# A change to a kernel

A Trainium2 kernel in raw Bass. Each change is traced through the code before it is run; then its result is given, and at the end why.

## The inputs

From the reference program:

~~~python
kernel_name = 'mk_flamingo_gated_d4_seqx_r4_d1a5c8'
~~~

The reference program's inputs, by name, type and shape:

~~~text
x: float32 [2, 1024, 256]
ctx_1024: float32 [2, 64, 256]
fside_BxS2_0: float32 [2, 64]
mask_BxSxS2_ik1: int32 [2, 1024, 64]
g_xattn: float32 [4]
g_ffn: float32 [4]
L0_xattn_Wq: float32 [256, 256]
L0_xattn_Wk: float32 [256, 256]
L0_xattn_Wv: float32 [256, 256]
L0_xattn_Wo: float32 [256, 256]
L0_ffn_Wg: float32 [8, 256]
L0_ffn_W1: float32 [8, 256, 1024]
L0_ffn_b1: float32 [8, 1024]
L0_ffn_W2: float32 [8, 1024, 256]
L0_ffn_b2: float32 [8, 256]
L1_xattn_Wq: float32 [256, 256]
L1_xattn_Wk: float32 [256, 256]
L1_xattn_Wv: float32 [256, 256]
L1_xattn_Wo: float32 [256, 256]
L1_ffn_ln1_w: float32 [256]
L1_ffn_ln2_w: float32 [256]
L1_ffn_Wq: float32 [256, 256]
L1_ffn_bq: float32 [256]
L1_ffn_Wk: float32 [256, 64]
L1_ffn_bk: float32 [64]
L1_ffn_Wv: float32 [256, 64]
L1_ffn_bv: float32 [64]
L1_ffn_qn_w: float32 [16]
L1_ffn_kn_w: float32 [16]
L1_ffn_Wg: float32 [16, 16]
L1_ffn_bg: float32 [16]
L1_ffn_Wo: float32 [256, 256]
L1_ffn_bo: float32 [256]
L1_ffn_Wr: float32 [256, 8]
L1_ffn_br: float32 [8]
L1_ffn_W1: float32 [8, 256, 1024]
L1_ffn_b1: float32 [8, 1024]
L1_ffn_W2: float32 [8, 512, 256]
L1_ffn_b2: float32 [8, 256]
L2_xattn_Wq: float32 [256, 256]
L2_xattn_bq: float32 [256]
L2_xattn_Wk: float32 [256, 256]
L2_xattn_bk: float32 [256]
L2_xattn_Wv: float32 [256, 256]
L2_xattn_bv: float32 [256]
L2_ffn_weight_q: int8 [256, 256]
L2_ffn_weight_scale: float32 [256]
L2_ffn_bias: float32 [256]
L3_xattn_ln_media_w: float32 [256]
L3_xattn_ln_media_b: float32 [256]
L3_xattn_ln_lat_w: float32 [256]
L3_xattn_ln_lat_b: float32 [256]
L3_xattn_Wq: float32 [256, 512]
L3_xattn_Wk: float32 [256, 512]
L3_xattn_Wv: float32 [256, 512]
L3_xattn_Wout: float32 [512, 256]
L3_ffn_gate_w: float32 [16, 256]
L3_ffn_w1: float32 [16, 128, 256]
L3_ffn_w2: float32 [16, 256, 128]
L3_ffn_sfc1: float32 [512, 256]
L3_ffn_sfc2: float32 [512, 256]
L3_ffn_sfc3: float32 [256, 512]
~~~

## The kernel

This version passes the check below. Parts that the changes do not touch are left out, as marked.

~~~python
from contextlib import ExitStack
import numpy as np
import concourse.bass as bass
from concourse import mybir
ALU = mybir.AluOpType
ACT = mybir.ActivationFunctionType
AX = mybir.AxisListType
F32 = mybir.dt.float32
BF16 = mybir.dt.bfloat16
I32 = mybir.dt.int32
U32 = mybir.dt.uint32
I8 = mybir.dt.int8
NT = 16
CAP = 538
# ... lines 15 to 17 left out
NEG = -1e30
# ... lines 19 to 21 left out
    at = 0
# ... lines 23 to 34 left out
class Engine:
    def __init__(self, sem):
        self.sem, self.n, self.queue, self.seen = sem, 0, [], {}
    def wait(self, *marks):
        for m in marks:
# ... lines 40 to 45 left out
            if self.seen.get(sem.name, 0) < v:
                self.seen[sem.name] = v
                self.queue.append(lambda e, sem=sem, v=v: e.wait_ge(sem, v))
    def op(self, fn, *marks):
        self.wait(*marks)
        self.n += 1
        self.queue.append(lambda e: fn(e).then_inc(self.sem, 1))
        return (self.sem, self.n)
# ... lines 54 to 56 left out
    def dma(self, lot, fn, *marks):
        self.wait(*marks)
        lot.n += 16
        self.queue.append(lambda e: fn(e).then_inc(lot.sem, 16))
# ... lines 61 to 69 left out
def bc(ap, axis, n):
    v = ap.unsqueeze(axis)
    shape = list(v.shape)
    shape[axis] = n
    return v.broadcast_to(shape)
def build(nc, d, out):
    with ExitStack() as ctx:
        arena = ctx.enter_context(nc.sbuf_tensor("arena", [128, 53200], F32))
        psum = ctx.enter_context(nc.psum_tensor("psum", [128, 8, 512], F32))
# ... lines 79 to 84 left out
        PE, ACTE, DVE, POOL, SP = (Engine(sem(n)) for n in ("pe", "act", "dve", "pool", "sp"))
# ... lines 86 to 90 left out
        def view(off, *dims):
            n = int(np.prod(dims))
            v = arena[:, off:off + n]
            if len(dims) == 1:
                return v
            names = "abcdef"[:len(dims)]
            return v.rearrange(f"p ({' '.join(names)}) -> p {' '.join(names)}",
                               **{k: s for k, s in zip(names, dims)})
        X = view(0, NT, 256)
        XN = view(4096, NT, 256)
        oXT, oAW, oW, oR, oC = 8192, 12288, 16384, 32768, 49152
        XT = view(oXT, 2, 2048)
# ... lines 103 to 113 left out
        MS = view(oT + 176, NT)
        TG = view(oT + 192, 8)
# ... lines 116 to 121 left out
        ident, ones = cst("ident"), cst("ones")
        bank_free = [None] * 8
        def mm(o, l, r, start, stop):
            return lambda e: e.matmul(o, l, r, start=start, stop=stop, skip_group_check=True)
        def group(items, *marks):
            PE.wait(*marks)
            for f in items[:-1]:
                PE.step(f)
            return PE.op(items[-1])
# ... lines 131 to 145 left out
        for buf, rows in ((xb0, RXA), (xb1, NB1 * 128), (xb3, NB3 * 128)):
# ... lines 147 to 160 left out
        ACTE.wait(t_c)
        PE.wait(t_c)
        POOL.wait(t_c)
# ... lines 164 to 168 left out
        tX = list(t_x)
# ... lines 170 to 173 left out
        def layernorm(src, dst, marks, eps=1e-5, war=None):
# ... lines 175 to 192 left out
        def to_xt(src, marks, banks=(6, 7), cols=None, war=None, dst=XT):
            done = []
            for i in range(NT // 2):
                b = banks[i % len(banks)]
                pt = psum[:, b, :].rearrange("p (t k q) -> p t k q", t=2, k=2)
                fs = []
# ... lines 199 to 206 left out
                else:
                    for k in range(2):
                        m2 = ACTE.op(lambda e, ov=ov, pt=pt, k=k: e.activation(
                            ov[:, :, k, :], pt[:, :, k, :], ACT.Identity, bias=cols[1][:, k:k + 1],
                            scale=cols[0][:, k:k + 1]), m, war)
# ... lines 212 to 216 left out
        xs = lambda t: X[:, t, :]
# ... lines 218 to 222 left out
        MX = view(oR + 7488, 2, 16)
        SMX = view(oR + 7520, 8)
        SSM = view(oR + 7528, 8)
        SRC_ = view(oR + 7536, 8)
        RC = view(oR + 7544, 2, 16)
        def xattn(L, entry):
            gate = TG[:, L:L + 1]
# ... lines 230 to 233 left out
            fs = [mm(kp[:, 128 * o:128 * o + 128], Wt[:, 1, k, 128 * o:128 * o + 128], ctxT[:, k, :], k == 0, k == 1)
# ... lines 235 to 251 left out
            fs = [mm(vp[64 * h:64 * h + 64, b, :], ctxT[:, k, 64 * b:64 * b + 64], Wt[:, 2, k, :], k == 0, k == 1)
# ... lines 253 to 257 left out
            for h in range(2):
                for b in range(2):
                    ov = VP[64 * h:64 * h + 64, b, :, 16 * h:16 * h + 16]
                    iv = vp[64 * h:64 * h + 64, b, :].rearrange("p (q h c) -> p q h c", h=2, c=16)[:, :, h, :]
                    if L == 2:
                        bv = sml("bvb")[64 * h:64 * h + 64, :].rearrange("p (q h c) -> p q h c", h=2, c=16)[:, :, h, :]
                        t_v = DVE.op(lambda e, ov=ov, iv=iv, bv=bv: e.tensor_tensor(ov, iv, bv, ALU.add), m, mo)
                    else:
                        t_v = DVE.op(lambda e, ov=ov, iv=iv: e.tensor_copy(ov, iv), m, mo)
            b_[1] = t_v
            tN = layernorm(xs, xn, tX)
            tT = to_xt(xn, tN)
            t_q = []
            for c in range(4):
                for o in range(2):
# ... lines 273 to 275 left out
                    if L == 2:
                        m = ACTE.op(lambda e, b=b, o=o, c=c: e.activation(
                            qT[:, o, 512 * c:512 * c + 512], psum[:, b, :], ACT.Identity,
                            bias=sml("bqc")[:, o:o + 1]), m, entry)
# ... lines 280 to 284 left out
            ON = view(4096, 2, 256)
            OT = view(4096 + 512, 2, 2, 128)
            marks = {}
            def normalise(t, bank, m):
                pv = psum[:, bank, 0:272].rearrange("p (q n) -> p q n", q=8)
                rc = RC[:, t % 2, :].rearrange("p (q h) -> p q h", h=2)
                m1 = DVE.op(lambda e: e.reciprocal(rc, pv[:, :, 32:34]), m)
                ov = ON[:, t % 2, :].rearrange("p (q h c) -> p q h c", q=8, h=2)
                m2 = DVE.op(lambda e: e.tensor_tensor(
# ... lines 294 to 297 left out
            def tr_o(t, m):
                pt = psum[:, 7, 0:256].rearrange("p (k q) -> p k q", k=2)
# ... lines 300 to 305 left out
            def w_o(t, m, bank=7):
                po = psum[:, bank, 0:256]
# ... lines 308 to 313 left out
            if L == 0:
                ET = view(oR + 8192, 8, 1024)
                for b in range(2):
                    t_e = []
                    for q in range(8):
# ... lines 319 to 322 left out
                        m1 = DVE.op(lambda e, q=q, bk=bk: e.tensor_reduce(
                            SMX[:, q:q + 1], psum[:, bk:bk + 2, :], AX.XY, ALU.max, negate=True), m)
                        m2 = ACTE.op(lambda e, q=q, bk=bk: e.activation(
                            ET[:, q, :].rearrange("p (a n) -> p a n", a=2), psum[:, bk:bk + 2, :], ACT.Exp,
                            bias=SMX[:, q:q + 1], accum_out=SSM[:, q:q + 1]), m1, marks.get(("pv", 7)), entry)
# ... lines 328 to 332 left out
                    tn, to = {}, {}
# ... lines 334 to 345 left out
            S = view(oR + 8192, 2, 1024)
            E = view(oR + 10240, 2, 1024)
            EV = view(oR + 12288, 2, 8, 128)
# ... lines 349 to 356 left out
            tE, tEV, tn, to = {}, {}, {}, {}
            for i in range(NT + 4):
                if i < NT:
# ... lines 360 to 362 left out
                    sv = S[:, t % 2, :].rearrange("p (h l) -> p h l", h=16)
                    add = sml("biasb").rearrange("p (b l) -> p b l", b=2)[:, b, :] if L == 1 else AM[:, t, :]
                    m1 = DVE.op(lambda e, sv=sv, bk=bk, add=add: e.tensor_tensor(
# ... lines 366 to 368 left out
                    m2 = DVE.op(lambda e, sv=sv, t=t: e.tensor_reduce(MX[:, t % 2, :], sv, AX.X, ALU.max), m1)
                    if L == 2:
                        m2 = DVE.op(lambda e, t=t: e.tensor_scalar(MX[:, t % 2, :], MX[:, t % 2, :], NEG * 1e-10, None,
# ... lines 372 to 389 left out
                if 0 <= j < NT:
                    for h in range(2):
                        pt = psum[:, 4 + h, :].rearrange("p (q n) -> p q n", q=4)
# ... lines 393 to 395 left out
                        dst = EV[:, j % 2, 4 * h:4 * h + 4, :]
# ... lines 397 to 409 left out
        def top(Lg, E, K, o, mark):
            LV = Lg
            OH = view(o, E, K * NT)
            EQ = view(o + 512, NT, E)
            ms = []
            M_ = view(o + 1536, 2, NT)
            MI = view(o + 1568, 2, NT)
            dsc = cst("desc")[:, 16 - E:16]
            m = mark
            for k in range(K):
                m1 = DVE.op(lambda e, k=k: e.tensor_reduce(M_[:, k, :], LV, AX.X, ALU.max), m)
                m2 = DVE.op(lambda e, k=k: e.tensor_tensor(EQ, LV, bc(M_[:, k, :], 2, E), ALU.is_equal), m1)
# ... lines 422 to 430 left out
        def ranks(OH, E, KT, o, bank, mark):
# ... lines 432 to 436 left out
            R = psum[:, bank, 0:n]
            m = group([mm(R, cst("tri"), ohf, True, False), mm(R, ones, SC, False, True)], m, bank_free[bank])
            return R.rearrange("p (e k) -> p e k", e=E), SC.rearrange("p (e k) -> p e k", e=E), m
        def blocks(SC, E, KT, NB, o, bank, mark):
# ... lines 441 to 449 left out
            m1 = DVE.op(lambda e: e.tensor_tensor(V1, INC, V0, ALU.subtract), m)
# ... lines 451 to 457 left out
        def pick(R, OH, add, E, KT, o, dst, mark, sum_only=False):
# ... lines 459 to 465 left out
        def scatter(buf, src, idx, k, lot_, marks, bound=None):
# ... lines 467 to 479 left out
        def ffn0(entry):
            gate = TG[:, 4:5]
            o = oR
            tN = layernorm(xs, xn, tX)
            tT = to_xt(xn, tN)
# ... lines 485 to 496 left out
            POS, EO, IDF = view(o + 1376, 32), view(o + 1408, 32), view(o + 16200, 2, 32)
            m1 = pick(R, OH, None, 8, 32, o, POS, mr)
            bank_free[1] = m1
            m2 = DVE.op(lambda e: e.tensor_scalar(EO, MI.rearrange("p a b -> p (a b)"), -float(CAP), 8.0 * CAP,
# ... lines 501 to 523 left out
            POOL.wait(t_is, l_z.all())
# ... lines 525 to 545 left out
            def turn(e_):
                xg, xt = Xg[:, e_ % 2], XgT[:, e_ % 2]
                last = []
                for k in range(2):
                    m = group([lambda e, a=a, k=k: e.transpose(psum[:, k, 128 * a:128 * a + 128],
                                                               xg[:, a, 128 * k:128 * k + 128], ident)
                               for a in range(4)], tg[e_], bank_free[k])
                    if k == 0:
                        m = ACTE.op(lambda e: e.activation(xt[:, 0, 0:512], psum[:, 0, :], ACT.Copy), m,
                                    t_w1.get(e_ - 2))
                    else:
                        m = DVE.op(lambda e: e.tensor_copy(xt[:, 1, 0:512], psum[:, 1, :]), m, t_w1.get(e_ - 2))
                    bank_free[k] = m
                    last.append(m)
                p2 = psum[:, 2, 0:52].rearrange("p (k n) -> p k n", k=2)
                m = group([lambda e, k=k: e.transpose(p2[:, k, :], xg[0:26, 4, 128 * k:128 * k + 128],
                                                      ident[0:26, 0:26]) for k in range(2)], bank_free[2])
                tb[e_] = m
                m = DVE.op(lambda e: e.tensor_copy(xt[:, :, 512:CAP], p2), m)
                bank_free[2] = m
                last.append(m)
                return last
            def up(e_, tx):
                w1 = view(oW + 4096 * (e_ % 4), 2, 1024)
                ms = []
                for f in range(8):
                    bk = 4 + 2 * (f % 2)
                    m = group([mm(psum[:, bk + c, 0:269], w1[:, k, 128 * f:128 * f + 128],
                                  XgT[:, e_ % 2, k, 269 * c:269 * c + 269], k == 0, k == 1)
                               for c in range(2) for k in range(2)], tx, t_w0[e_], bank_free[bk])
                    m2 = ACTE.op(lambda e, f=f, bk=bk: e.activation(
                        HT[:, e_ % 2, f, :].rearrange("p (c n) -> p c n", c=2), psum[:, bk:bk + 2, 0:269], ACT.Gelu,
                        bias=sml("b1c")[:, 8 * e_ + f:8 * e_ + f + 1]), m, t_w2.get(e_ - 2))
                    bank_free[bk] = m2
                    ms.append(m2)
                t_w1[e_] = m
                return ms[-1]
            def down(e_, th):
                w2 = view(oW + 4096 * (e_ % 4) + 2048, 8, 256)
                for a in range(5):
# ... lines 586 to 588 left out
                    m = group([mm(psum[0:n, bk, 0:256], HT[:, e_ % 2, f, 128 * a:128 * a + n], w2[:, f, :], f == 0, f == 7)
# ... lines 590 to 592 left out
                    m2 = DVE.op(lambda e, n=n, bk=bk, s=s: e.tensor_tensor(
                        Y[0:n, s, :], psum[0:n, bk, 0:256], B2[0:n, e_ % 2, :], ALU.add), m, tb2[e_], ty.get(s))
                    bank_free[bk] = m2
                    ty[s] = SP.dma(l_y[s], lambda e, n=n, a=a, s=s: e.dma_start(
                        yb0[CAP * e_ + 128 * a:CAP * e_ + 128 * a + n, :], Y[0:n, s, :]), m2)
                ty["b2", e_] = m2
# ... lines 599 to 604 left out
            tx = turn(0)
            for e_ in range(8):
# ... lines 607 to 609 left out
                if e_ + 1 < 8:
                    tx = turn(e_ + 1)
# ... lines 612 to 616 left out
            tr = {}
            POOL.wait(*[l.all() for l in l_y], t_ig, t_w2[7], ty["b2", 7])
            for t in range(NT):
                for k in range(2):
                    s = (2 * t + k) % 8
                    mg = gather(yb0, IG, NT * k + t, G[:, s, :], lg[s], tr.get(2 * t + k - 8))
                    tX[t] = tr[2 * t + k] = DVE.op(lambda e, t=t, k=k, s=s: e.scalar_tensor_tensor(
                        out=xs(t), in0=G[:, s, :], scalar=W12[:, k, t:t + 1], in1=xs(t), op0=ALU.mult, op1=ALU.add),
                        mg, t_w, tX[t])
            return [t_w2[4 + c] for c in range(4)]
        def ffn1(entry):
            gate = TG[:, 5:6]
            o = oR
            oA = oAW + 2048
# ... lines 631 to 643 left out
            m = DVE.op(lambda e: e.tensor_reduce(NBD, KW, AX.X, ALU.max, apply_absolute_value=True), m)
            t_nb = DVE.op(lambda e: e.tensor_scalar(NBD, NBD, -16.0, None, ALU.mult), m)
            QT = view(oW, 16384).bitcast(BF16).rearrange("p (h n) -> p h n", h=16)
            KT = view(o + 12288, 4096).bitcast(BF16).rearrange("p (h n) -> p h n", h=4)
            VX = view(o + 10752, NT, 4, 17)
            PT = view(o + 4608, 3, 4, 512)
            QKV = view(o, 2, 384)
            T1, T2 = view(o + 768, 2, 320), view(o + 1408, 2, 320)
# ... lines 652 to 655 left out
            t_vo = POOL.op(lambda e: e.memset(view(o + 10752, 1104), 0.0), entry)
            t_vo = POOL.op(lambda e: e.memset(VX[:, :, :, 16:17], 1.0), t_vo)
            va = lambda t, r: view(o + 10752 + 68 * t + 17 * r, 32)
            tN = layernorm(xs, xn, tX)
            t_rs = [None] * NT
            sq_mark = {}
            for g in range(4):
                for t in range(4 * g, 4 * g + 4):
                    m = sq_mark[t] = ACTE.op(lambda e, t=t: e.activation(SQ[:, 3 + t % 2, 0:256], xn(t), ACT.Square,
                                                                         accum_out=MS[:, t:t + 1]), tN[t], entry,
                                             sq_mark.get(t - 2))
                m = rstd(g, 1.0 / 256, 1e-6, m, MS, RS2)
                t_rs[4 * g:4 * g + 4] = [m] * 4
            tT = to_xt(xn, tN)
            st = {}
            t_qt = {}
            def mul_rope(t):
                s, b = t % 2, t % 2
                m = group([mm(psum[:, b, 0:384], XT[:, k, 128 * t:128 * t + 128], WQ[:, k, :], k == 0, k == 1)
                           for k in range(2)], tT[t], t_wqs, bank_free[b])
                m = DVE.op(lambda e: e.scalar_tensor_tensor(
                    out=QKV[:, s, :], in0=psum[:, b, 0:384], scalar=RS2[:, t:t + 1], in1=sml("bqkv"),
                    op0=ALU.mult, op1=ALU.add), m, t_rs[t], st.get(("t", t - 2)), entry)
                bank_free[b] = m
                x8 = QKV[:, s, 0:320].rearrange("p (h c) -> p h c", c=8)
                cs = cst("cos").rearrange("p (t c) -> p t c", c=8)[:, t % 8, :]
                sn = cst("sin").rearrange("p (t c) -> p t c", c=8)[:, t % 8, :]
# ... lines 683 to 690 stand in the diff
                s = t % 4
# ... lines 692 to 698 stand in the diff
                st["sq", t] = ACTE.op(lambda e: e.activation(SQ[:, t % 5, :], RO[:, s, :], ACT.Square), m,
                                      st.get(("l", t - 5)), sq_mark[NT - 1])
            def mean_sq(t):
                s = t % 4
                m = DVE.op(lambda e: e.tensor_reduce(MSH[:, s, :], SQ[:, t % 5, :].rearrange("p (h c) -> p h c", c=16),
                                                     AX.X, ALU.add), st["sq", t], st.get(("rs", t - 4)))
                st["ms", t] = m
                m = POOL.op(lambda e: e.tensor_scalar(RSH[:, s, :], MSH[:, s, :], 1.0 / 16, 1e-6, ALU.mult, ALU.add),
                            m, st.get(("qn", t - 4)))
                st["rs", t] = POOL.op(lambda e: e.tensor_tensor(
                    RSH[:, s, :], RSH[:, s, :], cst("nhalf")[:, 0:1].broadcast_to([128, 20]), ALU.pow), m)
            def parts(t):
                r3 = RO[:, t % 4, :].rearrange("p (h c) -> p h c", c=16)
                l3 = SQ[:, t % 5, :].rearrange("p (h c) -> p h c", c=16)
                m3 = PM[:, t % 2, :].rearrange("p (h c) -> p h c", c=16)
                return r3, l3, m3, QP[:, t % 3, 0:16], QP[:, t % 3, 16:20]
            def high(t):
                r3, l3, m3, qq, kk = parts(t)
                w = st.get(("tr", t - 3))
                m = DVE.op(lambda e: e.tensor_tensor(r3, r3, bc(RSH[:, t % 4, :], 2, 16), ALU.mult), st["rs", t])
                st["qn", t] = m
                st["h", t] = ACTE.op(lambda e: e.activation(qq[:, :, 0:3, :], bc(r3[:, 0:16, :], 2, 3), ACT.Copy), m, w)
                m = DVE.op(lambda e: e.tensor_tensor(r3[:, 16:20, :], r3[:, 16:20, :], bc(KW, 1, 4), ALU.mult), m, t_kw)
                st["kh", t] = DVE.op(lambda e: e.tensor_copy(kk[:, :, 0:4:3, :], bc(r3[:, 16:20, :], 2, 2)), m, w)
                st["kh2", t] = DVE.op(lambda e: e.tensor_copy(kk[:, :, 5, :], r3[:, 16:20, :]))
            def middle(t):
# ... lines 725 to 729 left out
                st["r1", t] = m
                m = DVE.op(lambda e: e.tensor_copy(m3, l3), m, st.get(("pm", t - 2)), st.get(("l", t - 2)))
                st["m", t] = m
                st["pm", t] = ACTE.op(lambda e: e.activation(qq[:, :, 3:5, :], bc(m3[:, 0:16, :], 2, 2), ACT.Copy), m)
            def low(t):
                r3, l3, m3, qq, kk = parts(t)
                DVE.op(lambda e: e.tensor_copy(kk[:, :, 1:5:3, :], bc(m3[:, 16:20, :], 2, 2)), st["m", t])
# ... lines 737 to 748 left out
                st["tr", t] = m
                ma = ACTE.op(lambda e: e.activation(QT[0:96, :, 128 * t:128 * t + 128], pq, ACT.Copy), m, entry)
                mb = DVE.op(lambda e: e.tensor_copy(KT[0:96, :, 128 * t:128 * t + 128], pk), m, entry)
# ... lines 752 to 759 left out
            proj = [st["tr", z], st["l", z], st["pm", z], st["t", z], st["ro", z]]
            GOT = [view(oXT, 2, 2048), view(o, 2, 2048)]
            OE = view(o + 4096, 512)
# ... lines 763 to 766 left out
            def score(u):
# ... lines 768 to 772 left out
                for h in range(2):
                    bk = 2 * (pair[0] % 3)
                    pair[0] += 1
                    m = group([mm(psum[:, bk + r, 0:n], KT[0:96, 2 * h + r, 1024 * b + 128 * kt:1024 * b + 128 * kt + 128],
                                  QT[0:96, 4 * (2 * h + r) + j, 1024 * b + q0:1024 * b + q0 + n], True, True)
                               for r in range(2)],
                              *[t_qt[8 * b + i] for i in range(8)], bank_free[bk], bank_free[bk + 1])
                    m = ACTE.op(lambda e, h=h, bk=bk: e.activation(PT[:, s, 2 * h:2 * h + 2, 0:n], psum[:, bk:bk + 2, 0:n],
                                                                   ACT.Exp, bias=NBD[:, 0:1]),
                                m, t_nb, pv_done.get(u - 3), proj)
                    bank_free[bk] = bank_free[bk + 1] = m
                    if kt >= 4 * qc:
                        m = POOL.op(lambda e, h=h: e.tensor_tensor(
                            PT[:, s, 2 * h:2 * h + 2, 0:128], PT[:, s, 2 * h:2 * h + 2, 0:128],
                            bc(cst("caus"), 1, 2), ALU.mult), m)
                    me.append(m)
                pe_exp[u] = me
            def value(u):
                b, j, qc, kt = units[u]
                q0 = max(512 * qc, 128 * kt)
                n = 512 * (qc + 1) - q0
                c = 8 * b + 2 * j + qc
                ob = 6 + c % 2
                end = kt == 4 * qc + 3
                pv_done[u] = group([mm(psum[32 * r:32 * r + 32, ob, q0 - 512 * qc:512], va(8 * b + kt, r),
                                       PT[:, u % 3, r, 0:n], kt == 0, end) for r in range(4)],
                                   pe_exp[u], bank_free[ob] if kt == 0 else None)
                if end:
                    m = DVE.op(lambda e: e.tensor_copy(OE, psum[:, ob, :]), pv_done[u], proj, mk_.get(("g", c - 1)))
                    later[u + 4] = lambda: spread(c, m)
            def spread(c, m):
# ... lines 804 to 806 left out
                m = group([mm(psum[:, ob, :], cst("sel"), OE, True, True)], m)
                m = DVE.op(lambda e: e.reciprocal(gv, psum[:, ob, :]), m, proj)
                m = mk_["n", c] = DVE.op(lambda e: e.tensor_tensor(gv, OE, gv, ALU.mult), m)
                later[now[0] + 2] = lambda: gating(c, m, gv)
            def gating(c, m, gv):
                ob = 6 + c % 2
                m = group([mm(psum[:, ob, :], WG, gv, True, True)], m, t_wq)
                m = bank_free[ob] = ACTE.op(lambda e: e.activation(OE, psum[:, ob, :], ACT.Exp, bias=NBG, scale=-1.0),
                                            m, t_nbg)
                m = DVE.op(lambda e: e.tensor_scalar(OE, OE, 1e30, 1.0, ALU.min, ALU.add), m)
                m = DVE.op(lambda e: e.reciprocal(OE, OE), m)
                m = mk_["g", c] = DVE.op(lambda e: e.tensor_tensor(gv, gv, OE, ALU.mult), m)
# ... lines 819 to 821 left out
            for u in range(len(units) + 8):
# ... lines 823 to 827 left out
                if 2 <= u <= len(units) + 1:
                    value(u - 2)
# ... lines 830 to 865 left out
            tT = to_xt(lambda t: H2[:, t, :], tH)
# ... lines 867 to 889 left out
            POOL.wait(t_sl, l_z.all())
# ... lines 891 to 893 left out
            XGT, XG = view(q + 3072, 2, 2, 128), view(q + 3584, 2, 256)
# ... lines 895 to 902 left out
            def turn(j):
                m = group([lambda e, k=k: e.transpose(psum[:, 0, 128 * k:128 * k + 128],
                                                      XG[:, j % 2, 128 * k:128 * k + 128], ident) for k in range(2)],
                          tg[j], bank_free[0])
                tt[j] = m
                for k in range(2):
                    m2 = ACTE.op(lambda e, k=k: e.activation(XGT[:, j % 2, k, :], psum[:, 0, 128 * k:128 * k + 128],
                                                             ACT.Copy, scale=sml("ln2c")[:, k:k + 1]), m, tu.get(j - 2),
                                 l_s.all())
                bank_free[0] = m2
                tx[j] = m2
            def up(j):
# ... lines 915 to 919 left out
                fs = []
                for c in range(2):
                    fs.append(lambda e, c=c: e.matmul(
# ... lines 923 to 925 left out
                    for k in range(2):
                        fs.append(lambda e, c=c, k=k: e.matmul(
# ... lines 928 to 931 left out
                tu[j] = group(fs)
                m = ACTE.op(lambda e: e.activation(SG[:, j % 2, :], psum[:, bk + 1, :], ACT.Sigmoid), tu[j], tac.get(j - 2),
# ... lines 934 to 938 left out
            def down(j):
                m = group([lambda e, f=f: e.transpose(psum[:, 5, 128 * f:128 * f + 128],
                                                      AC[:, j % 2, 128 * f:128 * f + 128], ident) for f in range(4)],
# ... lines 942 to 947 left out
                fs = [lambda e: e.matmul(psum[:, bk, 0:256], onb[0:3, :],
                                         B2R[:, bass.ds(regs[j], 1), :].rearrange("p e n -> p (e n)"),
                                         start=True, stop=False, skip_group_check=True)]
                for f in range(4):
                    fs.append(lambda e, f=f: e.matmul(
# ... lines 953 to 955 left out
                tyo[j] = group(fs, m, t_w2, bank_free[bk])
                m = ACTE.op(lambda e: e.activation(Y[:, j % 2, :], psum[:, bk, 0:256], ACT.Copy), tyo[j], ty.get(j - 2),
# ... lines 958 to 962 left out
            turn(0)
            for j in range(NB1 + 1):
                if j < NB1:
                    up(j)
                if j + 1 < NB1:
                    turn(j + 1)
# ... lines 969 to 975 left out
            tr = {}
            POOL.wait(*[l.all() for l in l_y], tu[NB1 - 1])
            for t in range(NT):
                s = t % 8
                mg = gather(yb1, SLI, t, G[:, s, :], lg[s], tr.get(t - 8))
                m = DVE.op(lambda e, t=t, s=s: e.tensor_tensor(G[:, s, :], G[:, s, :], xn(t), ALU.add), mg, tb_[t])
                tX[t] = tr[t] = DVE.op(lambda e, t=t, s=s: e.scalar_tensor_tensor(
                    out=xs(t), in0=G[:, s, :], scalar=gate, in1=xs(t), op0=ALU.mult, op1=ALU.add), m)
        def ffn2(entry):
            gate = TG[:, 6:7]
# ... lines 986 to 993 left out
            V = view(o + 2048, 2, 256)
            MAG = 12582912.0
            tN = layernorm(xs, xn, tX)
            st = {}
            for t in range(NT + 1):
                if t < NT:
                    s = t % 2
                    c = slice(t, t + 1)
                    m = DVE.op(lambda e, t=t, c=c: e.tensor_reduce(AMX[:, c], xn(t), AX.X, ALU.max,
                                                                   apply_absolute_value=True), tN[t], entry)
                    m = DVE.op(lambda e, c=c: e.tensor_scalar(XSC[:, c], AMX[:, c], 1e-6, 1.0 / 127, ALU.max, ALU.mult), m)
                    m = DVE.op(lambda e, c=c: e.reciprocal(INV[:, c], XSC[:, c]), m)
# ... lines 1006 to 1016 left out
                    m = ACTE.op(lambda e, s=s, pb=pb: e.activation(QTT[:, s, :, :].rearrange("p k n -> p (k n)"), pb,
                                                                   ACT.Copy), m, st.get(("m", t - 2)), entry)
                    bank_free[s] = m
                    st["q", t] = m
                j = t - 1
                if j >= 0:
                    s = j % 2
                    po = psum[:, 2 + s, 0:256]
                    m = group([mm(po, QTT[:, s, k, :], WB[:, k, :], k == 0, k == 1) for k in range(2)],
                              st["q", j], t_wb, bank_free[2 + s])
                    st["m", j] = m
                    m = DVE.op(lambda e, j=j, s=s, po=po: e.scalar_tensor_tensor(
                        out=V[:, s, :], in0=po, scalar=XSC[:, j:j + 1], in1=sml("wsb"), op0=ALU.mult, op1=ALU.mult),
                        m, st.get(("x", j - 2)))
                    bank_free[2 + s] = m
                    m = POOL.op(lambda e, s=s: e.tensor_tensor(V[:, s, :], V[:, s, :], sml("q8b"), ALU.add), m)
                    st["x", j] = tX[j] = DVE.op(lambda e, j=j, s=s: e.scalar_tensor_tensor(
                        out=xs(j), in0=V[:, s, :], scalar=gate, in1=xs(j), op0=ALU.mult, op1=ALU.add), m)
        def xattn3(entry):
            gate = TG[:, 3:4]
            o = oR
            WQ, WK, WV = view(oW, 2, 512), view(oW + 1024, 2, 512), view(oW + 2048, 2, 512)
# ... lines 1039 to 1051 stand in the diff
            m = DVE.op(lambda e: e.bn_aggr(MV[:, 0, :], ST[:, 0, :]), m)
            m = rstd(0, 1.0, 1e-5, m, MV[:, :, 1], RS)
            m = DVE.op(lambda e: e.tensor_scalar(CN, CN, MV[:, 0, 0:1], RS[:, 0:1], ALU.subtract, ALU.mult), m)
            m = group([lambda e, k=k: e.transpose(psum[:, 0, 128 * k:128 * k + 128], CN[:, 128 * k:128 * k + 128], ident)
                       for k in range(2)], m, bank_free[0])
            for k in range(2):
                t_ct = ACTE.op(lambda e, k=k: e.activation(CT[:, k, :], psum[:, 0, 128 * k:128 * k + 128], ACT.Identity,
                                                           bias=sml("mbc")[:, k:k + 1], scale=sml("mwc")[:, k:k + 1]),
                               m, entry)
            bank_free[0] = t_ct
            tN = layernorm(xs, xn, tX)
            tN = layernorm(xn, xn, tN)
            tT = to_xt(xn, tN, cols=(sml("lwc"), sml("lbc")))
            marks = {}
            ring = [0]
            side = [0]
            def evac(dst, src, *ms):
                side[0] += 1
                if side[0] % 2:
                    return ACTE.op(lambda e: e.activation(dst, src, ACT.Copy), *ms)
                return DVE.op(lambda e: e.tensor_copy(dst, src), *ms)
            for b in range(2):
                prev = marks.get("pv_all")
                t_q, t_k, t_v = [], [], []
                def project(fs, dst, n_rows, n, lst, *ms):
                    bk = ring[0] % 6
                    ring[0] += 1
                    m = group([f(psum[0:n_rows, bk, 0:n]) for f in fs], *ms, bank_free[bk])
                    bank_free[bk] = evac(dst, psum[0:n_rows, bk, 0:n], m, prev, entry)
                    lst.append(bank_free[bk])
                tm = [tT[8 * b + i] for i in range(8)]
                for w, dst, lst in ((WQ, QT, t_q), (WK, KT, t_k)):
                    for c in range(2):
                        for h in range(4):
                            project([lambda p, k=k, w=w, h=h, c=c: mm(
                                p, w[:, k, 128 * h:128 * h + 128],
                                XT[:, k, 1024 * b + 512 * c:1024 * b + 512 * c + 512], k == 0, k == 1) for k in range(2)],
                                dst[:, h, 512 * c:512 * c + 512], 128, 512, lst, t_w3a, tm)
                for h in range(4):
                    project([lambda p, k=k, h=h: mm(p, WK[:, k, 128 * h:128 * h + 128], CT[:, k, 64 * b:64 * b + 64],
                                                    k == 0, k == 1) for k in range(2)],
                            KT[:, h, 1024:1088], 128, 64, t_k, t_ct)
                for i in range(8):
                    project([lambda p, k=k, i=i: mm(p, XT[:, k, 1024 * b + 128 * i:1024 * b + 128 * i + 128], WV[:, k, :],
                                                    k == 0, k == 1) for k in range(2)], V[:, i, :], 128, 512, t_v)
# ... lines 1097 to 1178 stand in the diff
            w1 = view(oW + 4096, 16, 2, 128)
            w2 = view(oW + 8192, 16, 256)
            F1, F2 = view(oW + 12288, 2, 512), view(oW + 13312, 2, 512)
            F3 = view(oW + 14336, 4, 256)
            tN = layernorm(xs, xn, tX)
            tT = to_xt(xn, tN)
            PL, m = logits(XT, tT, sml("wg3"), 16, 0)
            HS = view(o, 4, 2048)
            w = o + 8192
            Lg = view(w + 3200, NT, 16)
            m = DVE.op(lambda e: e.tensor_copy(Lg, PL), m, entry)
            bank_free[0] = m
            OH, M_, MI, m = top(Lg, 16, 2, w, m)
            GW = view(oT + 378, 16)
            W12 = view(w + 3456, 2, NT)
            m1 = DVE.op(lambda e: e.tensor_tensor(GW, M_[:, 1, :], M_[:, 0, :], ALU.subtract), m)
            m1 = ACTE.op(lambda e: e.activation(GW, GW, ACT.Exp), m1)
            R, SC, mr = ranks(OH, 16, 32, w, 1, m)
            m2 = DVE.op(lambda e: e.tensor_scalar(W12[:, 0, :], GW, 1.0, None, ALU.add), m1)
            m2 = DVE.op(lambda e: e.reciprocal(W12[:, 0, :], W12[:, 0, :]), m2)
            m2 = DVE.op(lambda e: e.tensor_scalar(W12[:, 0, :], W12[:, 0, :], gate, None, ALU.mult), m2)
            t_w = DVE.op(lambda e: e.tensor_tensor(W12[:, 1, :], W12[:, 0, :], GW, ALU.mult), m2)
# ... lines 1201 to 1206 left out
            POOL.wait(t_sl, l_z.all())
# ... lines 1208 to 1213 left out
            for c in range(4):
                for f in range(4):
                    b1, b2 = 2 * (n % 2) + 2, 2 * (n % 2) + 3
                    s = n % 2
                    m1 = group([mm(psum[:, b1, :], F1[:, k, 128 * f:128 * f + 128], XT[:, k, 512 * c:512 * c + 512],
                                   k == 0, k == 1) for k in range(2)], t_w3b, tT[4 * c], tT[4 * c + 3], bank_free[b1])
                    m2 = group([mm(psum[:, b2, :], F2[:, k, 128 * f:128 * f + 128], XT[:, k, 512 * c:512 * c + 512],
                                   k == 0, k == 1) for k in range(2)], bank_free[b2])
                    sv = S1[:, s, :]
                    hv = HS[:, f, 512 * c:512 * c + 512]
                    m = ACTE.op(lambda e, sv=sv, b1=b1: e.activation(sv, psum[:, b1, :], ACT.Sigmoid), m1,
                                st.get(n - 2), entry)
                    m = DVE.op(lambda e, sv=sv, b1=b1: e.tensor_tensor(sv, psum[:, b1, :], sv, ALU.mult), m)
                    bank_free[b1] = m
                    m = DVE.op(lambda e, sv=sv, b2=b2, hv=hv: e.tensor_tensor(hv, psum[:, b2, :], sv, ALU.mult), m, m2,
# ... lines 1229 to 1233 left out
                for t in range(4 * c, 4 * c + 4):
                    bk = 6 + t % 2
                    m = group([mm(psum[:, bk, 0:256], HS[:, f, 128 * t:128 * t + 128], F3[:, f, :], f == 0, f == 3)
                               for f in range(4)], t_hs[c], bank_free[bk])
                    tX[t] = bank_free[bk] = DVE.op(lambda e, t=t, bk=bk: e.scalar_tensor_tensor(
                        out=xs(t), in0=psum[:, bk, 0:256], scalar=gate, in1=xs(t), op0=ALU.mult, op1=ALU.add), m)
            q = w + 4624
            XG, XGT, H, HTT = view(q, 3, 256), view(q + 768, 2, 2, 128), view(q + 1280, 2, 128), view(q + 1536, 2, 128)
# ... lines 1242 to 1249 left out
            def turn(j):
                bk = j % 2
                m = group([lambda e, k=k: e.transpose(psum[:, bk, 128 * k:128 * k + 128],
                                                      XG[:, j % 3, 128 * k:128 * k + 128], ident) for k in range(2)],
                          tg[j], bank_free[bk])
                tt[j] = m
                bank_free[bk] = tx[j] = ACTE.op(lambda e: e.activation(
                    XGT[:, j % 2, :, :].rearrange("p k n -> p (k n)"), psum[:, bk, 0:256], ACT.Copy),
                    m, tu.get(j - 2), entry)
            def up(j):
# ... lines 1260 to 1268 left out
                m = ACTE.op(lambda e: e.activation(SGM[:, j % 2, :], psum[:, bk, 0:128], ACT.Sigmoid), tu[j],
# ... lines 1270 to 1272 left out
            def down(j):
                bk = 4 + j % 2
                m = group([lambda e: e.transpose(psum[:, bk, 0:128], H[:, j % 2, :], ident)], th[j], bank_free[bk])
# ... lines 1276 to 1279 left out
            def last(j):
# ... lines 1281 to 1285 left out
                bank_free[bk] = m = ACTE.op(lambda e: e.activation(Y[:, j % 3, :], psum[:, bk, 0:256], ACT.Copy),
# ... lines 1287 to 1290 left out
            turn(0)
            for j in range(NB3 + 2):
                if j < NB3:
                    up(j)
                if j + 1 < NB3:
                    turn(j + 1)
# ... lines 1297 to 1300 left out
                if 2 <= j:
                    last(j - 2)
            G = view(oXT, 8, 256)
            lg = [lot("lgg") for _ in range(8)]
            tr = {}
            POOL.wait(*[l.all() for l in l_y], t_w)
# ... lines 1307 to 1386 left out
def lay_out(i):
    f = lambda n: np.asarray(i[n])
    tok = lambda a: np.ascontiguousarray(a.reshape(16, 128, -1).transpose(1, 0, 2))
    rows = lambda a, k: np.ascontiguousarray(a.reshape(k, 128, -1).transpose(1, 0, 2))
# ... lines 1391 to 1425 left out
        at, n = SML[name]
# ... lines 1427 to 1468 left out
~~~

## The check

Each version is built for the chip and then run in the instruction-level simulator with its race detector on. The run must end, and the outputs must be finite and agree with the reference within bounds. A version can fail by a data race, a semaphore race, a deadlock, NaN or inf, wrong values, a read of memory that it has not written, or a refusal by the build. The simulator fills memory that was never written with NaN and refuses most reads of bytes that still belong to an earlier tile.

## Change 1, to the kernel above

~~~diff
--- before.py
+++ after.py
@@ -683,8 +683,9 @@
                 w = st.get(("ro", t - 2))
                 m1 = POOL.op(lambda e: e.tensor_tensor(T1[:, s, :].rearrange("p (h c) -> p h c", c=8), x8,
                                                        bc(cs, 1, 40), ALU.mult), m, w)
-                POOL.op(lambda e: e.tensor_tensor(T2[:, s, :].rearrange("p (h c) -> p h c", c=8), x8,
-                                                  bc(sn, 1, 40), ALU.mult), m, w)
+                m2 = DVE.op(lambda e: e.tensor_tensor(T2[:, s, :].rearrange("p (h c) -> p h c", c=8), x8,
+                                                      bc(sn, 1, 40), ALU.mult), m, w)
+                st["t2", t] = m2
                 st["t", t] = POOL.op(lambda e: e.tensor_copy(
                     VX[:, t, :, 0:16], QKV[:, s, 320:384].rearrange("p (v c) -> p v c", v=4)), m, t_vo)
             def add_rope(t):
@@ -692,7 +693,7 @@
                 r4 = RO[:, s, :].rearrange("p (h a c) -> p h a c", a=2, c=8)
                 a4 = T1[:, t % 2, :].rearrange("p (h a c) -> p h a c", a=2, c=8)
                 b4 = T2[:, t % 2, :].rearrange("p (h a c) -> p h a c", a=2, c=8)
-                w = [st["t", t], st.get(("h", t - 4)), st.get(("r1", t - 4))]
+                w = [st["t", t], st["t2", t], st.get(("h", t - 4)), st.get(("r1", t - 4))]
                 DVE.op(lambda e: e.tensor_tensor(r4[:, :, 0, :], a4[:, :, 0, :], b4[:, :, 1, :], ALU.subtract), w)
                 m = DVE.op(lambda e: e.tensor_tensor(r4[:, :, 1, :], a4[:, :, 1, :], b4[:, :, 0, :], ALU.add))
                 st["ro", t] = m
@@ -1039,13 +1040,14 @@
             WO3 = view(oW + 3072, 4, 256)
             QT, KT = view(o, 4, 1024), view(o + 4096, 4, 1088)
             V = view(o + 8448, 9, 512)
-            P = view(o + 13056, 2, 1088)
-            CT = view(o + 15232, 2, 128)
-            CN = view(o + 15488, 256)
-            NM, SM, RI = view(o + 15744, 2, 8), view(o + 15760, 2, 8), view(o + 15776, 2, 8)
-            PTT = view(oAW, 2, 9, 128)
-            ON = view(oAW + 2304, 2, 512)
+            PTT = [view(o + 13056, 9, 128), view(o + 14208, 9, 128), view(oAW, 9, 128), view(oAW + 1152, 9, 128)]
+            CT, CN = view(o + 15360, 2, 128), view(o + 15616, 256)
+            OE, ON = view(oAW + 2304, 512), view(oAW + 2816, 512)
             OTT = view(oAW + 3328, 4, 128)
+            MXC, NM, SM, SC_ = (view(oAW + 3840 + 16 * i, 2, 8) for i in range(4))
+            RI, N8 = view(oAW + 3904, 2, 8), view(oAW + 3920, 1)
+            P, CS = view(4096, 3, 1088), view(4096 + 3264, 512)
+            t_n8 = POOL.op(lambda e: e.memset(N8, -0.125), entry)
             l_cx = lot("lcx")
             m = SP.dma(l_cx, lambda e: e.dma_start(CN, d["ctx"]), entry)
             m = DVE.op(lambda e: e.bn_stats(ST[:, 0, :], CN), m)
@@ -1097,82 +1099,118 @@
                 project([lambda p, k=k: mm(p, CT[:, k, 64 * b:64 * b + 64], WV[:, k, :], k == 0, k == 1)
                          for k in range(2)], V[0:64, 8, :], 64, 512, t_v)
                 units = [(t, h) for t in range(8) for h in range(8)]
+                turns = [0]
+                def context(t):
+                    m = group([mm(psum[:, 7, 64 * h:64 * h + 64],
+                                  QT[64 * (h % 2):64 * (h % 2) + 64, h // 2, 128 * t:128 * t + 128],
+                                  KT[64 * (h % 2):64 * (h % 2) + 64, h // 2, 1024:1088], True, True) for h in range(8)],
+                              t_q, t_k, bank_free[7])
+                    m1 = DVE.op(lambda e: e.tensor_reduce(
+                        MXC[:, t % 2, :], psum[:, 7, :].rearrange("p (h l) -> p h l", h=8), AX.X, ALU.max),
+                        m, marks.get(("nm", 8 * t - 9)), entry)
+                    marks["cs", t] = ACTE.op(lambda e: e.activation(CS, psum[:, 7, :], ACT.Copy),
+                                             m, m1, marks.get(("e", 8 * t - 1)), tT[15])
+                    bank_free[7] = marks["cs", t]
                 def score(u):
                     t, h = units[u]
-                    bk = 3 * (h % 2)
+                    bk = 2 * (u % 2)
                     r0 = 64 * (h % 2)
-                    m = group([mm(psum[:, bk + c, 0:n], QT[r0:r0 + 64, h // 2, 128 * t:128 * t + 128],
-                                  KT[r0:r0 + 64, h // 2, 512 * c:512 * c + n], True, True)
-                               for c, n in ((0, 512), (1, 512), (2, 64))], t_q, t_k,
-                              bank_free[bk], bank_free[bk + 1], bank_free[bk + 2])
-                    sv = psum[:, bk:bk + 3, :].rearrange("p a n -> p (a n)")[:, 0:1088]
-                    m1 = DVE.op(lambda e: e.tensor_reduce(NM[:, t % 2, h:h + 1], sv, AX.X, ALU.max, negate=True), m, entry)
-                    m1 = POOL.op(lambda e: e.tensor_scalar(NM[:, t % 2, h:h + 1], NM[:, t % 2, h:h + 1], 0.125, None,
-                                                           ALU.mult), m1)
-                    m2 = ACTE.op(lambda e: e.activation(P[:, u % 2, :], sv, ACT.Exp, bias=NM[:, t % 2, h:h + 1],
-                                                        scale=0.125, accum_out=SM[:, t % 2, h:h + 1]),
-                                 m1, marks.get(("tr", b, u - 2)), entry, prev)
-                    for c in range(3):
-                        bank_free[bk + c] = m2
-                    marks["e", b, u] = m2
+                    m = group([mm(psum[:, bk + c, :], QT[r0:r0 + 64, h // 2, 128 * t:128 * t + 128],
+                                  KT[r0:r0 + 64, h // 2, 512 * c:512 * c + 512], True, True) for c in range(2)],
+                              t_q, t_k, bank_free[bk], bank_free[bk + 1])
+                    sv = psum[:, bk:bk + 2, :].rearrange("p a n -> p (a n)")
+                    nm = NM[:, t % 2, h:h + 1]
+                    m1 = DVE.op(lambda e: e.tensor_reduce(nm, sv, AX.X, ALU.max), m, marks.get(("e", u - 16)), entry)
+                    m1 = DVE.op(lambda e: e.scalar_tensor_tensor(out=nm, in0=nm, scalar=MXC[:, t % 2, h:h + 1], in1=N8,
+                                                                 op0=ALU.max, op1=ALU.mult), m1, t_n8, marks["cs", t])
+                    marks["nm", u] = m1
+                    w = [marks.get(("tr", u - 3)), marks.get(("ri", t - 2)), entry, prev, tT[15]]
+                    m2 = ACTE.op(lambda e: e.activation(P[:, u % 3, 0:1024], sv, ACT.Exp, bias=nm,
+                                                        scale=0.125, accum_out=SM[:, t % 2, h:h + 1]), m1, w)
+                    bank_free[bk] = bank_free[bk + 1] = m2
+                    marks["e", u] = ACTE.op(lambda e: e.activation(
+                        P[:, u % 3, 1024:1088], CS[:, 64 * h:64 * h + 64], ACT.Exp, bias=nm, scale=0.125,
+                        accum_out=SC_[:, t % 2, h:h + 1]), marks["cs", t])
                 def turn(u):
                     ms = []
                     for g, (i0, i1) in enumerate(((0, 4), (4, 8), (8, 9))):
-                        bk = 6
+                        bk = 4 + turns[0] % 2
+                        turns[0] += 1
                         rows = 128 if g < 2 else 64
                         m = group([lambda e, i=i, bk=bk, i0=i0, rows=rows: e.transpose(
                             psum[0:rows, bk, 128 * (i - i0):128 * (i - i0) + 128],
-                            P[:, u % 2, 128 * i:128 * i + rows], ident) for i in range(i0, i1)],
-                            marks["e", b, u], bank_free[bk])
-                        dst = PTT[0:rows, u % 2, i0:i1, :].rearrange("p i n -> p (i n)")
+                            P[:, u % 3, 128 * i:128 * i + rows], ident) for i in range(i0, i1)],
+                            marks["e", u], bank_free[bk])
+                        dst = PTT[u % 4][0:rows, i0:i1, :].rearrange("p i n -> p (i n)")
                         src = psum[0:rows, bk, 0:128 * (i1 - i0)]
-                        bank_free[bk] = evac(dst, src, m, marks.get(("pv", b, u - 2)), entry, prev)
-                        ms.append(bank_free[bk])
-                    marks["tr", b, u] = m
-                    marks["pt", b, u] = ms
+                        w = [m, marks.get(("pv", u - 4)), entry, prev]
+                        if g == 0:
+                            m2 = ACTE.op(lambda e, dst=dst, src=src: e.activation(dst, src, ACT.Copy), w)
+                        else:
+                            m2 = DVE.op(lambda e, dst=dst, src=src: e.tensor_copy(dst, src), w)
+                        bank_free[bk] = m2
+                        ms.append(m2)
+                    marks["tr", u] = m
+                    marks["pt", u] = ms
                 def value(u):
                     t, h = units[u]
-                    po = psum[:, 7, 64 * h:64 * h + 64]
-                    m = group([mm(po, PTT[0:(128 if i < 8 else 64), u % 2, i, :],
-                                  V[0:(128 if i < 8 else 64), i, 64 * h:64 * h + 64], i == 0, i == 8) for i in range(9)],
-                              marks["pt", b, u], t_v, bank_free[7])
-                    marks["pv", b, u] = m
-                    marks["pv_all"] = m
-                    if h == 7:
-                        s = t % 2
-                        m1 = DVE.op(lambda e: e.reciprocal(RI[:, s, :], SM[:, s, :]), m)
-                        m1 = DVE.op(lambda e: e.tensor_tensor(
-                            ON[:, s, :].rearrange("p (h c) -> p h c", h=8),
-                            psum[:, 7, :].rearrange("p (h c) -> p h c", h=8), bc(RI[:, s, :], 2, 64), ALU.mult),
-                            m1, marks.get(("to", t - 2)))
-                        bank_free[7] = m1
-                        marks["on", t] = m1
-                def out_t(t):
-                    m = group([lambda e, k=k: e.transpose(psum[:, 6, 128 * k:128 * k + 128],
-                                                          ON[:, t % 2, 128 * k:128 * k + 128], ident) for k in range(4)],
-                              marks["on", t], bank_free[6])
-                    marks["to", t] = m
-                    m = ACTE.op(lambda e: e.activation(OTT.rearrange("p k n -> p (k n)"), psum[:, 6, :], ACT.Copy),
-                                m, marks.get("wo"))
-                    bank_free[6] = m
-                    m = group([mm(psum[:, 6, 0:256], OTT[:, k, :], WO3[:, k, :], k == 0, k == 3) for k in range(4)], m)
+                    fs = []
+                    for i in range(9):
+                        k = 128 if i < 8 else 64
+                        for a in range(2):
+                            fs.append(mm(psum[64 * a:64 * a + 64, 6, 64 * h:64 * h + 128],
+                                         V[0:k, i, 64 * (h + a):64 * (h + a) + 64], PTT[(u + a) % 4][0:k, i, :],
+                                         i == 0, i == 8))
+                    m = group(fs, marks["pt", u], marks["pt", u + 1], t_v, bank_free[6] if h == 0 else None)
+                    marks["pv", u] = marks["pv", u + 1] = marks["pv_all"] = m
+                    if h == 6:
+                        m1 = DVE.op(lambda e: e.tensor_copy(OE, psum[:, 6, :]), m, marks.get(("t1", t - 1)), entry)
+                        bank_free[6] = marks["oe", t] = m1
+                        ri = RI[:, t % 2, :]
+                        m1 = DVE.op(lambda e: e.tensor_tensor(ri, SM[:, t % 2, :], SC_[:, t % 2, :], ALU.add),
+                                    marks["e", 8 * t + 7], marks.get(("on", t - 2)), entry)
+                        marks["ri", t] = DVE.op(lambda e: e.reciprocal(ri, ri), m1)
+                def out_1(t):
+                    m = group([lambda e, k=k: e.transpose(psum[:, 7, 128 * k:128 * k + 128],
+                                                          OE[:, 128 * k:128 * k + 128], ident) for k in range(4)],
+                              marks["oe", t], bank_free[7])
+                    marks["t1", t] = m
+                    bank_free[7] = marks["on", t] = DVE.op(lambda e: e.tensor_tensor(
+                        ON.rearrange("p (h c) -> p h c", h=8), psum[:, 7, :].rearrange("p (h c) -> p h c", h=8),
+                        bc(RI[:, t % 2, :], 2, 64), ALU.mult), m, marks["ri", t], marks.get(("t2", t - 1)), entry)
+                def out_2(t):
+                    m = group([lambda e, k=k: e.transpose(psum[:, 7, 128 * k:128 * k + 128],
+                                                          ON[:, 128 * k:128 * k + 128], ident) for k in range(4)],
+                              marks["on", t], bank_free[7])
+                    marks["t2", t] = m
+                    bank_free[7] = marks["ott", t] = ACTE.op(lambda e: e.activation(
+                        OTT.rearrange("p k n -> p (k n)"), psum[:, 7, :], ACT.Copy), m, marks.get("wo"), entry)
+                def out_3(t):
+                    m = group([mm(psum[:, 7, 0:256], OTT[:, k, :], WO3[:, k, :], k == 0, k == 3) for k in range(4)],
+                              marks["ott", t], bank_free[7])
                     marks["wo"] = m
                     g = 8 * b + t
-                    tX[g] = DVE.op(lambda e: e.scalar_tensor_tensor(out=xs(g), in0=psum[:, 6, 0:256], scalar=gate,
-                                                                    in1=xs(g), op0=ALU.mult, op1=ALU.add), m)
-                    bank_free[6] = tX[g]
+                    bank_free[7] = tX[g] = DVE.op(lambda e: e.scalar_tensor_tensor(
+                        out=xs(g), in0=psum[:, 7, 0:256], scalar=gate, in1=xs(g), op0=ALU.mult, op1=ALU.add), m)
                 n = len(units)
-                for u in range(n + 3):
+                context(0)
+                for u in range(n + 8):
                     if u < n:
                         score(u)
-                    if 1 <= u <= n:
-                        turn(u - 1)
+                        if u % 8 == 7 and u + 1 < n:
+                            context(u // 8 + 1)
                     if 2 <= u <= n + 1:
-                        value(u - 2)
-                    if u >= 10 and (u - 10) % 8 == 0:
-                        out_t((u - 10) // 8)
-                marks = {"pv_all": marks["pv_all"], "wo": marks["wo"],
-                         ("to", -2): marks["to", 6], ("to", -1): marks["to", 7]}
+                        turn(u - 2)
+                    if u >= 4 and u % 2 == 0 and u - 4 < n:
+                        value(u - 4)
+                    if u >= 11 and (u - 11) // 8 < 8:
+                        f = {0: out_1, 1: out_2, 2: out_3}.get((u - 11) % 8)
+                        if f:
+                            f((u - 11) // 8)
+                last = 7
+                marks = {"pv_all": marks["pv_all"], "wo": marks["wo"], ("t1", -1): marks["t1", last],
+                         ("t2", -1): marks["t2", last], ("on", -1): marks["on", last], ("on", -2): marks["on", last],
+                         ("ri", -1): marks["ri", last], ("ri", -2): marks["ri", last]}
         def ffn3(entry):
             gate = TG[:, 7:8]
             o = oR
~~~

### Trace

1. Hunks in order.
 - Hunk 1 (`mul_rope`): the product into `T2` moves from POOL to DVE, with new mark `st["t2", t]`.
 - Hunk 2 (`add_rope`): `w` gains `st["t2", t]`.
 - Hunk 3 (`xattn3` layout): four `PTT` slots; `CT` and `CN` moved; `OE`, one `ON`, `MXC`, `SC_`, `N8` added; `P` gets three slots at arena column 4096 and `CS` follows it; there is a POOL memset of `N8`.
 - Hunk 4 (attention body): `context` is new on bank 7; scores use banks 0-3, `turn` banks 4-5, `value` bank 6 with transposed output, `out_1/2/3` bank 7; the marks lose their `b` key and are rebuilt per `b`.

2. Hunk 1. The DVE op reads `x8` (QKV slot s) and waits on `m`, the DVE write of QKV, so the same-engine read-after-write carries a semaphore. `T2[s]` was last read by `add_rope(t-2)` on DVE, and `w = st.get(("ro", t - 2))` covers that. Can QKV slot s be overwritten at t+2 under a reader? POOL's readers end with `st["t", t]`, which the write waits on. DVE's own reader, the `T2` product, is awaited through `st["t2", t]` in `add_rope(t)`, which DVE runs before that write. The operands are plain SBUF. Later reuse of `view(o, 2, 2048)` waits on `proj`, which holds `st["ro", z]`, and that lies behind the `T2` reads.

3. Layout. The PTT slots are o+13056..14208, o+14208..15360, oAW..+1152 and +1152..2304. `CT` is o+15360..15616 and `CN` 15616..15872, below o+16384 = oC. In oAW: OE 2304..2816, ON 2816..3328, OTT 3328..3840, four small arrays 3840..3904, RI ..3920, N8 at 3920; the region ends at 4096. `V` ends at o+8448+4608 = 13056. No overlap. The makeup of `entry` is left out.

4. `P` covers 4096..7360 and `CS` 7360..7872, inside XN (4096..8192). Could XN still be in use? `to_xt` reads XN through PE transposes, and both first writers wait on `tT[15]`, the evacuation after the last transposes. Afterwards the projections read XT at 8192, not XN.

5. At the far end, ffn3's layernorm writes XN tile 0 while `tX[0]` is an old mark from b=0. DVE's queue, however, first contains `out_3(7)`, which waits on the PE output product issued after every transpose of `P`. The last ACT op, the OTT copy, waits on `t2`, also after them. Layernorm's body is left out; its printed inputs on DVE already come behind that point.

6. Softmax. `context(t)` writes 8 x 64 = 512 columns, and DVE takes the maximum into `MXC`. The ACT copy waits on `m1`, so the two readers do not meet in bank 7. Score: `nm = max(nm, MXC) * N8`, with N8 = -0.125 and a [128,1] view; that is the correct bias for `scale=0.125`. It waits on `m1`, `t_n8` and `marks["cs", t]`, the last of which follows the MXC reduction. The second exp reads CS after waiting for `cs`, and its bias was already awaited by the first exp. SM + SC_ gives the whole sum over 1088 keys.

7. Reuse of the small arrays. NM at u=16 waits `("e", 0)`. MXC at t=2 waits `("nm", 7)`, the last unit of t=0. CS at t=1 waits `("e", 7)`, issued by `score(7)` just before `context(1)`. SM and SC_ at t=2 wait `("ri", 0)`, issued at u=10, before u=16. RI at t waits `("on", t-2)`. All are issued before they are asked for.

8. `P` and `PTT`. `score(3)` runs at u=3 and waits `("tr", 0)`, made at u=2. `turn(4)` runs at u=6 and waits `("pv", 0)`, made at u=4; `turn(5)` waits `("pv", 1)`, set by the same call. `value(0)` at u=4 needs `pt` 0 and 1, from u=2 and u=3. At the end, `turn(63)` is at u=65 and `value(62)` at u=66. `out_1/2/3(7)` come at 67, 68, 69, within the range to 71.

9. `value` geometry. lhsT is V with 64 columns, so there are 64 output partitions at 64a; rhs is PTT with 128 columns. The output is `psum[64a:64a+64, 6, 64h:64h+128]` for h = 0, 2, 4, 6, which fills all 512 columns. Does interleaving two open groups clear partial sums? `start` clears over bank x the 32-partition quadrants written, and a=0 and a=1 occupy different quadrants; the Trainium skill's PSUM page calls such groups independent. Earlier head pairs lose bits, not data. Block k of `OE`, transposed, gives [query, 64a+c] for head 2k+a, which is exactly what `ON` expects.

10. The last key chunk uses columns 1024:1088 of `P`, and rows 0:64 in `PTT[...][0:64, 8]` and `V[0:64, 8]`. All are written, and the unwritten upper halves are never read.

11. Bank 7 order: `context(t+1)` at u=8t+7, then `out_1` at 8t+11, `out_2` 8t+12, `out_3` 8t+13, then `context(t+2)` at 8t+15. Each replaces `bank_free[7]` and the next waits on it. Bank 6 is released by the `OE` copy at h==6, and the next h==0 waits for it. Banks 4/5 alternate through `turns`, with `bank_free` between users.

12. `context` raises a sharper question. Even heads use rows 0-63 of the array and odd heads rows 64-127, and all eight products write all partitions of bank 7 with nothing between them. The skill's PSUM page says different row tiles may not write one bank at the same time, and reports collision errors on the chip. This is a real hardware hazard. The columns are disjoint and each product is a single start-and-stop matmul on one in-order PE queue, so the values are right where execution is serial. The TensorE page states that matmuls start and complete in program order, but that does not exclude overlap. Whether the simulator models row-tile overlap cannot be read from the code.

13. Passage from b=0 to b=1. `prev = marks.get("pv_all")` is PE's last value group, behind all scores and transposes, so QT, KT, V, P and PTT are safe. NM: DVE already waited on `("e", 63)` for `ri`. OE, ON, RI, SM and SC_ use the carried `t1`, `t2`, `on` and `ri` keys. CS has only ACT readers, and the new copy into it waits on the PE products of `context(0)`, which lie behind `turn(63)`'s wait on `("e", 63)`. `marks["wo"]` guards OTT.

14. Deadlock: every mark is a tuple returned by an op already queued, so the queues follow one common issue order and no cycle can form. The lists `w` contain `entry`; how `wait` unpacks a list is left out.

15. Weighing. Buffers, slots, banks and values all close. The riskiest new access in the other parts is `P` over XN, closed by `tT[15]` going in and by the queue order behind `out_3(7)` coming out. The one open place is the row-tile sharing of bank 7 in `context`, which would surface as a bank conflict if the simulator models it. With PE taken as one in-order stream, the version is expected to pass.

Verdict before the run: it passes the check (chance of passing: 70 in 100).

### Result

The version failed with a data race.

~~~text
PsumBankConflict: PSUM bank conflict (core 0): PE WRITE(psum) and the earlier PE WRITE(psum) both use PSUM bank 7, partitions 0-31, and nothing orders them: the earlier instruction is PE instruction #3629 and engine PE is only synchronized with PE instructions through #3616. PSUM collision: two Tensor Engine matmuls from different row tiles (stationary operands at SBUF partitions 0 and 64, tiling mode 64x128) write the same PSUM bank quadrant (partitions 0-127 and 0-127) without ordering. The PE array runs different row tiles of one tiling mode concurrently; on trn2 this is NRT error 1004 (PSUM_COLLISION) at 4 or more fp32 columns per matmul and silently wrong sums at 1-2 columns.
Prior Instruction I-6560 :  PE Matmult out=[dt.float32@psum_set+3584:[[4096, 128], [1, 64]]] in=[dt.float32@arena_set+37888:[[53200, 64], [1, 64]], dt.float32@arena_set+32768:[[53200, 64], [1, 128]]] start_tensor_calc=True stop_tensor_calc=True tile_size=(64, 128) tile_position=(0, 0) 
Current Instruction I-6561 :  PE Matmult out=[dt.float32@psum_set+3648:[[4096, 128], [1, 64]]] in=[dt.float32@arena_set+3442688:[[53200, 64], [1, 64]], dt.float32@arena_set+3437568:[[53200, 64], [1, 128]]] start_tensor_calc=True stop_tensor_calc=True tile_size=(64, 128) tile_position=(64, 0) 
~~~

## Trying a fix

Step 12 found this fault: I-6560, operands at partition 0, and I-6561, operands at partition 64, are heads 0 and 1 of `context(0)` in bank 7. A repair must put a completed PE mark between the row tiles; grouping heads by parity needs one.

~~~diff
--- before.py
+++ after.py
@@ -1102,8 +1102,10 @@
                 turns = [0]
                 def context(t):
-                    m = group([mm(psum[:, 7, 64 * h:64 * h + 64],
-                                  QT[64 * (h % 2):64 * (h % 2) + 64, h // 2, 128 * t:128 * t + 128],
-                                  KT[64 * (h % 2):64 * (h % 2) + 64, h // 2, 1024:1088], True, True) for h in range(8)],
-                              t_q, t_k, bank_free[7])
+                    m = bank_free[7]
+                    for r in range(2):
+                        m = group([mm(psum[:, 7, 64 * h:64 * h + 64],
+                                      QT[64 * r:64 * r + 64, h // 2, 128 * t:128 * t + 128],
+                                      KT[64 * r:64 * r + 64, h // 2, 1024:1088], True, True) for h in range(r, 8, 2)],
+                                  t_q, t_k, m)
                     m1 = DVE.op(lambda e: e.tensor_reduce(
                         MXC[:, t % 2, :], psum[:, 7, :].rearrange("p (h l) -> p h l", h=8), AX.X, ALU.max),
~~~

The second group waits on the mark of the last even head, so the odd row tile starts after the even one has completed, and the maximum waits for both. Columns stay 64h, so values are unchanged. `score` keeps each parity in its own bank pair, and `value` uses only row tiles that start at 0. The risks are `Engine.wait`, partly left out, treating a PE mark on PE differently, and a later fault hidden by this one. The first is unlikely. Chance of passing: 82 in 100.

The patched version passed the check.

The run confirms that one wait between the even and the odd heads is enough for the check; the patched version was not run on a chip. The patch cures the fault and gives up the overlap of the two row tiles inside `context`. The text before the patch says that a repair "must put a completed PE mark between the row tiles". That is too strict, because separate banks for the parities would also do. The first hunk was not tested alone.

## Why change 1 failed

The deciding rule is in the message and on the PSUM page of the Trainium skill: different row tiles may not write one bank at once, and software must order them. `group` waits only at its head, so its neighbouring products had no wait between them. At 64 fp32 columns per product, the chip would be expected to raise error 1004 too. Before the change, `bk = 3 * (h % 2)` in `score` kept the parities in banks 0-2 and 3-5.

The trace in hindsight. Step 12 reached the exact lines and the exact rule, called the sharing "a real hardware hazard", then set it aside: "the values are right where execution is serial". Step 15 made the verdict depend on "With PE taken as one in-order stream". Starting and completing in program order does not rule out overlap, as step 12 itself admitted, and the TensorE page describes row tiles running concurrently. The remaining doubt, whether the simulator models this, was answered with a pass although the check runs a race detector and the PSUM page gives a measured error. Step 15's claim that banks all close contradicts its own open place.

To carry over. When products from different row tiles of one tiling mode (operands that start at different partitions, such as 0 and 64) write the same 32-partition quadrant of one PSUM bank, check for a completion wait or an explicit drain wherever the row tile changes. Disjoint columns and PE queue order do not replace it.
